# Expert gates broadcast through a DRAM scratch tensor and DMA instead of selection matmuls

A Trainium2 kernel in raw Bass, reviewed for correctness before it was run.

## The reference

~~~python
import numpy as np
import jax
import jax.numpy as jnp
def _softmax(x, axis=-1):
    return jax.nn.softmax(x, axis=axis)
def _gelu(x):
    return jax.nn.gelu(x, approximate=True)
def _silu(x):
    return jax.nn.silu(x)
def _sigmoid(x):
    return jax.nn.sigmoid(x)
def _layernorm(x, axis=-1, eps=1e-05):
    m = jnp.mean(x, axis=axis, keepdims=True)
    v = jnp.var(x, axis=axis, keepdims=True)
    return (x - m) / jnp.sqrt(v + eps)
def _scatter_add(tgt, idx, src, axis=0):
    return tgt.at[idx].add(src)
def _segment_sum(src, seg, n):
    return jax.ops.segment_sum(src, seg, n)
kernel_name = 'mk_seq_preln_d1_jaxref_r8_72a439'
def setup_inputs(seed: int=0):
    np.random.seed(seed)
    _w = jnp.asarray
    def _L0_attn_setup():
        import jax, jax.numpy as jnp
        import numpy as np
        B, N, D = (4, 512, 128)
        H, F = (16, 128)
        HD = D // H
        key = jax.random.key(seed)
        k1, k2, k3, k4, k5 = jax.random.split(key, 5)
        x = jax.random.normal(k1, (B, N, D), dtype=jnp.float32)
        W_qkv = jax.random.normal(k2, (3 * D, D), dtype=jnp.float32) * np.sqrt(2.0 / D)
        proj = jax.random.normal(k3, (H, HD, F), dtype=jnp.float32) / np.sqrt(HD)
        W_out = jax.random.normal(k4, (D, D), dtype=jnp.float32) * np.sqrt(2.0 / D)
        b_out = jnp.zeros((D,), dtype=jnp.float32)
        return {'x': x, 'W_qkv': W_qkv, 'proj': proj, 'W_out': W_out, 'b_out': b_out}
    _L0_attn_in = _L0_attn_setup()
    def _L0_ffn_setup():
        import jax, jax.numpy as jnp
        import numpy as np
        EMBED_DIM = 128
        HIDDEN_DIM = 512
        NUM_EXPERTS = 8
        TOP_K = 2
        key = jax.random.key(seed)
        ks = jax.random.split(key, 4)
        std1 = float(np.sqrt(2.0 / EMBED_DIM))
        std2 = float(np.sqrt(2.0 / HIDDEN_DIM))
        x = jax.random.normal(ks[0], (1, 256, EMBED_DIM), dtype=jnp.float32)
        w_router = jax.random.normal(ks[1], (EMBED_DIM, NUM_EXPERTS), dtype=jnp.float32) * 0.02
        w1 = jax.random.normal(ks[2], (NUM_EXPERTS, EMBED_DIM, HIDDEN_DIM), dtype=jnp.float32) * std1
        b1 = jnp.zeros((NUM_EXPERTS, HIDDEN_DIM), dtype=jnp.float32)
        w2 = jax.random.normal(ks[3], (NUM_EXPERTS, HIDDEN_DIM, EMBED_DIM), dtype=jnp.float32) * std2
        b2 = jnp.zeros((NUM_EXPERTS, EMBED_DIM), dtype=jnp.float32)
        return {'x': x, 'w_router': w_router, 'w1': w1, 'b1': b1, 'w2': w2, 'b2': b2}
    _L0_ffn_in = _L0_ffn_setup()
    _d = {'L0_attn_x': _L0_attn_in['x'], 'L0_attn_W_qkv': _L0_attn_in['W_qkv'], 'L0_attn_proj': _L0_attn_in['proj'], 'L0_attn_W_out': _L0_attn_in['W_out'], 'L0_attn_b_out': _L0_attn_in['b_out'], 'L0_ffn_w_router': _L0_ffn_in['w_router'], 'L0_ffn_w1': _L0_ffn_in['w1'], 'L0_ffn_b1': _L0_ffn_in['b1'], 'L0_ffn_w2': _L0_ffn_in['w2'], 'L0_ffn_b2': _L0_ffn_in['b2']}
    _x0 = _d['L0_attn_x']
    _d['L0_attn_x'] = jax.random.normal(jax.random.fold_in(jax.random.key(seed), 1), (8, 256, 128), dtype=_x0.dtype)
    del _x0
    return _d
def reference(L0_attn_x, L0_attn_W_qkv, L0_attn_proj, L0_attn_W_out, L0_attn_b_out, L0_ffn_w_router, L0_ffn_w1, L0_ffn_b1, L0_ffn_w2, L0_ffn_b2):
    def _L0_attn_ref(x, W_qkv, proj, W_out, b_out):
        import jax, jax.numpy as jnp
        import numpy as np
        B, N, D = (4, 512, 128)
        H, F = (16, 128)
        HD = D // H
        b, n, d = x.shape
        qkv = x @ W_qkv.T
        q, k, v = jnp.split(qkv, 3, axis=-1)
        reshp = lambda t: t.reshape(b, n, H, HD).transpose(0, 2, 1, 3)
        q, k, v = (reshp(q), reshp(k), reshp(v))
        q_p = jax.nn.elu(jnp.einsum('bhnd,hdf->bhnf', q, proj)) + 1.0
        k_p = jax.nn.elu(jnp.einsum('bhnd,hdf->bhnf', k, proj)) + 1.0
        kv = jnp.einsum('bhnf,bhnd->bhfd', k_p, v)
        attn = jnp.einsum('bhnf,bhfd->bhnd', q_p, kv)
        k_sum = k_p.sum(axis=2)
        z = 1.0 / (jnp.einsum('bhnf,bhf->bhn', q_p, k_sum) + 1e-08)
        attn = attn * z[..., None]
        attn = attn.transpose(0, 2, 1, 3).reshape(b, n, d)
        return attn @ W_out.T + b_out
    def _L0_ffn_ref(x, w_router, w1, b1, w2, b2):
        import jax, jax.numpy as jnp
        import numpy as np
        EMBED_DIM = 128
        HIDDEN_DIM = 512
        NUM_EXPERTS = 8
        TOP_K = 2
        orig_shape = x.shape
        xf = x.reshape(-1, EMBED_DIM)
        logits = xf @ w_router
        probs = jax.nn.softmax(logits, axis=-1)
        topk_w, topk_idx = jax.lax.top_k(probs, TOP_K)
        mask = jax.nn.one_hot(topk_idx, NUM_EXPERTS, dtype=xf.dtype)
        weights = jnp.sum(topk_w[..., None] * mask, axis=1)
        h = jnp.einsum('te,ieh->tih', xf, w1) + b1
        h = jax.nn.gelu(h)
        out = jnp.einsum('tih,ihe->tie', h, w2) + b2
        out = jnp.sum(out * weights[..., None], axis=1)
        return out.reshape(orig_shape)
    x = L0_attn_x
    x = x + _L0_attn_ref(_layernorm(x, axis=-1), L0_attn_W_qkv, L0_attn_proj, L0_attn_W_out, L0_attn_b_out)
    x = x + _L0_ffn_ref(_layernorm(x, axis=-1), L0_ffn_w_router, L0_ffn_w1, L0_ffn_b1, L0_ffn_w2, L0_ffn_b2)
    return x
_drawn_inputs = setup_inputs
def setup_inputs(seed=0):
    import zlib
    import numpy as np
    out = dict(_drawn_inputs(seed))
    spreads = {'L0_attn_b_out': (0.0, 0.1), 'L0_ffn_b1': (0.0, 0.377), 'L0_ffn_b2': (0.0, 0.378)}
    factors = {}
    for name, (base, spread) in spreads.items():
        noise = np.random.default_rng([zlib.crc32(name.encode()), seed]).standard_normal(out[name].shape)
        drawn = base * np.exp(spread * noise) if base else spread * noise
        out[name] = jnp.asarray(drawn.astype(out[name].dtype))
    for name, factor in factors.items():
        out[name] = (out[name] * factor).astype(out[name].dtype)
    return out
~~~

## The kernel before

This version passed the check below.

Parts that the change does not touch are left out, as marked.

~~~python
import math
from contextlib import ExitStack
import concourse.bass as bass
from concourse import mybir
F32 = mybir.dt.float32
F32R = mybir.dt.float32r
U32 = mybir.dt.uint32
ALU = mybir.AluOpType
ACT = mybir.ActivationFunctionType
AX = mybir.AxisListType
P = 128
D = 128
B, N = 8, 256
T = B * N // P
TPB = N // P
H, HD, F = 16, 8, 128
G = 4
HG = H // G
KS = 97
U = 16
RING = 4
FR = 8
SLOT = 16
CH = 4
TC = T // CH
E, HID = 8, 512
C = HID // P
GT = 512
NG = T * P // GT
EPS = 1e-5
GR = 40
LAG = 3
UE = E * C
CONSTS = 6
def build(nc, x, wqkvT, proj3, woT, bout, wr, wcat, b1, b2, ident, expert_no, pick, out):
    with ExitStack() as ctx:
        def sb(name, shape, dt=F32):
            return ctx.enter_context(nc.sbuf_tensor(name, shape, dt))
        def ps(name, shape):
            return ctx.enter_context(nc.psum_tensor(name, shape, F32))
        def sem(name):
            return ctx.enter_context(nc.semaphore(name))
        ident_s = sb("ident_s", [P, P])
        wqkvT_s = sb("wqkvT_s", [D, 3 * D])
        woT_s = sb("woT_s", [D, D])
# ... lines 46 to 48 left out
        w_raw = sb("w_raw", [P, 2, 2, HID])
        w_hi = sb("w_hi", [P, 2, E, HID], F32R)
        w_lo = sb("w_lo", [P, 2, E, HID], F32R)
        b1_s = sb("b1_s", [P, E, C])
        b2_s = sb("b2_s", [D, E])
        expert_no_s = sb("expert_no_s", [P, E])
        pick_st = sb("pick_st", [GR, E * P], F32R)
        half_neg = sb("half_neg", [P, TC])
        euler = sb("euler", [P, (GT // P) * E])
        warm = sb("warm", [P, 1])
        x_all = sb("x_all", [P, T, D])
        stats = sb("stats", [P, T, 6])
        mv = sb("mv", [P, T, 2])
# ... lines 62 to 64 left out
        v_all = sb("v_all", [P, T, D])
        v_z = sb("v_z", [P, 2, TPB, H, 2 * SLOT])
        stack = sb("stack", [KS, 2, G, 2, N], F32R)
        exps = sb("exps", [P, RING, 512])
        feats = sb("feats", [P, FR, 512])
        xn = feats[:, 0:2, :].rearrange("p k (j d) -> p k j d", d=D)
        proj_raw = feats[0:KS, 4:8, :].rearrange("p a n -> p (a n)")
        xnT = exps[:, 0:2, :]
        pick_raw = exps[0:GR, 2:4, :].rearrange("p a n -> p (a n)")
        kvT = sb("kvT", [P, 2 * F])
        kv_z = sb("kv_z", [F, H, 2 * SLOT])
        atT = sb("atT", [P, 2 * N])
        rden = sb("rden", [P, TPB * H])
        attn = sb("attn", [P, TPB, D])
        attnT = sb("attnT", [D, N])
        stats2 = sb("stats2", [P, TPB, 6])
        mv2 = sb("mv2", [P, TPB, 2])
        rstd2 = sb("rstd2", [P, TPB])
        x1_cur = sb("x1_cur", [P, 2, TPB, D])
        xn2 = sb("xn2", [P, TPB, D])
        xn2T = v_all[:].rearrange("p t d -> p (t d)")
        lmax = sb("lmax", [P, T])
        lexp = sb("lexp", [P, T, E])
        lsum = sb("lsum", [P, T])
        probs = sb("probs", [P, T, E])
        top8 = sb("top8", [P, T, 8])
        topi = sb("topi", [P, T, 8], U32)
        topf = sb("topf", [P, T, 2])
        chosen = sb("chosen", [P, 2, T, E])
        gate = sb("gate", [P, T, GR])
        res = sb("res", [P, GT // P, D])
        gel = feats[:, 0:4, :]
        acc = feats[:, 4, :]
        gated = feats[:, 6:8, :]
        gate_w = exps[:, 0:2, :]
        gate_g = stack[0:GR, 0].rearrange("p g s n -> p (g s n)").rearrange("p (g n) -> p g n", n=GT)
        gel_hi = qk_hi[:, 0, :].rearrange("p (a n) -> p a n", n=GT)
        gel_lo = qk_lo[:, 0, :].rearrange("p (a n) -> p a n", n=GT)
        x_hi = qk_hi[:, 1, :].rearrange("p (g n) -> p g n", n=GT)
        x_lo = qk_lo[:, 1, :].rearrange("p (g n) -> p g n", n=GT)
        feat_ps = ps("feat_ps", [P, RING, 512])
        kv_ps = ps("kv_ps", [P, 512])
        at_ps = ps("at_ps", [P, 512])
        mix_ps = ps("mix_ps", [P, 512])
        x_ps = ps("x_ps", [P, 512])
        consts_in = sem("consts_in")
        first_in = sem("first_in")
        ones_in = sem("ones_in")
        projw_in = sem("projw_in")
        pick_in = sem("pick_in")
        w_in = [sem("w_in_even"), sem("w_in_odd")]
        x_in = [sem("x_in_first"), sem("x_in_rest")]
        pool_set = sem("pool_set")
        proj_split = sem("proj_split")
        ln_stats = sem("ln_stats")
        ln_mv = sem("ln_mv")
# ... lines 121 to 155 left out
        xn2T_sb = sem("xn2T_sb")
        logit_mm = sem("logit_mm")
        route = sem("route")
        lexp_done = sem("lexp_done")
        whi_done = sem("whi_done")
        wlo_done = sem("wlo_done")
        pick_done = sem("pick_done")
        xhi_done = sem("xhi_done")
        xlo_done = sem("xlo_done")
        gates_done = sem("gates_done")
        shifted = sem("shifted")
        gateT_ps = sem("gateT_ps")
        gateT_hi = sem("gateT_hi")
        gateT_lo = sem("gateT_lo")
        hid_mm = sem("hid_mm")
        gelu_done = sem("gelu_done")
        ghi_act = sem("ghi_act")
        ghi_dve = sem("ghi_dve")
        glo_done = sem("glo_done")
        down_mm = sem("down_mm")
        wb_mm = sem("wb_mm")
        wb_sb = sem("wb_sb")
        gated_done = sem("gated_done")
        acc_done = sem("acc_done")
        back_ps = sem("back_ps")
        res_done = sem("res_done")
        stored = sem("stored")
        pe_met = sem("pe_met")
        dve_met = sem("dve_met")
        pool_met = sem("pool_met")
        sp_met = sem("sp_met")
        stack_in = [sem("stack_in_even"), sem("stack_in_odd")]
        stack_first = [sem(f"stack_first_{g}") for g in range(G)]
        logits_at = ((0, T - GT // P, kv_ps), (T - GT // P, T, at_ps))
        def is_first(b):
            return isinstance(b, int) and b == 0
        block = ctx.enter_context(nc.Block())
        @block.sync
        def _(sp):
            xt = x.rearrange("(t p) d -> p t d", p=P)
            sp.dma_start(x_all[:, 0:TC, :], xt[:, 0:TC, :]).then_inc(x_in[0], 16)
            sp.dma_start(ident_s[:], ident).then_inc(first_in, 16)
            sp.dma_start(wqkvT_s[:], wqkvT).then_inc(first_in, 16)
            sp.dma_start(x_all[:, TC:T, :], xt[:, TC:T, :]).then_inc(x_in[1], 16)
            sp.dma_start(proj_raw, proj3).then_inc(projw_in, 16)
            sp.dma_start(pick_raw, pick).then_inc(pick_in, 16)
            for k in range(2):
                sp.dma_start(w_raw[:, k, :, :], wcat[k]).then_inc(w_in[k], 16)
            hi_v = qk_hi[:].bitcast(F32).rearrange("p s (b n) -> p s b n", n=N)
            lo_v = qk_lo[:].bitcast(F32).rearrange("p s (b n) -> p s b n", n=N)
            st = stack[:].bitcast(F32)
            def stack_batch(b, k, hi_rows, lo_rows):
                for g in range(G):
                    there = stack_first[g] if is_first(b) else stack_in[k]
                    rows = slice(32 * g, 32 * g + 32)
                    for at, src in ((0, hi_rows), (32, lo_rows), (64, hi_rows)):
                        sp.dma_start(st[at:at + 32, k, g, :, :], src[rows]).then_inc(there, 16)
            sp.dma_start(woT_s[:], woT).then_inc(consts_in, 16)
            sp.dma_start(bout_s[:], bout).then_inc(consts_in, 16)
            sp.dma_start(wr_s[:], wr).then_inc(consts_in, 16)
            sp.dma_start(expert_no_s[:], expert_no).then_inc(consts_in, 16)
            sp.dma_start(b1_s[:], b1).then_inc(consts_in, 16)
            sp.dma_start(b2_s[:], b2).then_inc(consts_in, 16)
            sp.wait_ge(proj_split, 1)
            for k in range(2):
# ... lines 221 to 224 left out
            for b in range(2):
                stack_batch(b, b, hi_v[:, :, b, :], lo_v[:, :, b, :])
            wcat_v = wcat.rearrange("(i k) p w n -> i k p w n", k=2)
            hi_k = qk_hi[:].bitcast(F32).rearrange("p s (i k n) -> p s i k n", n=N, k=2)
            lo_k = qk_lo[:].bitcast(F32).rearrange("p s (i k n) -> p s i k n", n=N, k=2)
            with sp.Fori(1, B // 2) as i:
                for k in range(2):
                    sp.wait_ge(feat_mm, i * (2 * U) + (k - 1) * U)
                    sp.sem_inc(sp_met)
                    sp.wait_ge(hi_done, i + 1)
                    sp.sem_inc(sp_met)
                    sp.wait_ge(lo_done, i + 1)
                    sp.sem_inc(sp_met)
                    stack_batch(i, k, hi_k[:, :, i, k, :], lo_k[:, :, i, k, :])
                    sp.wait_ge(wlo_done, i * 2 + (k - 1))
                    sp.sem_inc(sp_met)
                    sp.dma_start(w_raw[:, k, :, :], wcat_v[i, k]).then_inc(w_in[k], 16)
            ot = out.rearrange("(g t p) d -> g p t d", p=P, t=GT // P)
            for g in range(NG):
                sp.wait_ge(res_done, g + 1)
                sp.dma_start(ot[g], res[:]).then_inc(stored, 16)
                sp.wait_ge(stored, 16 * (g + 1))
        def batches(eng, body):
            body(0, 0, 0, True, False, False)
            body(1, 1, 0, True, True, False)
            with eng.Fori(0, B // 2 - 1) as i:
                body(i * 2 + 2, 0, i + 1, True, True, True)
                body(i * 2 + 3, 1, i + 1, True, True, True)
        GATES_AT = {0: 0, 18: 1, 22: 2, 26: 3}
        def gate_bank(q):
            return kv_ps if q == 0 else at_ps
        def wide_bank(g):
            return kv_ps if is_first(g) else at_ps
        def groups(eng, body):
            body(0, True, False)
            body(1, True, True)
            with eng.Fori(2, NG) as g:
                body(g, True, True)
            body(NG, False, True)
        x1_v = x_all[:].rearrange("p (b j) d -> p b (j d)", j=TPB)
        xn2T_v = xn2T.rearrange("p (b n) -> p b n", n=N)
        @block.gpsimd
        def _(pool):
            pool.memset(half_neg[:], -0.5).then_inc(pool_set, 1)
            pool.memset(euler[:], math.e).then_inc(pool_set, 1)
            for c in range(CH):
                ts = slice(c * TC, (c + 1) * TC)
                pool.wait_ge(ln_mv, TC * (c + 1))
                pool.tensor_scalar(rstd[:, ts], mv[:, ts, 1], EPS, None, ALU.add).then_inc(ln_veps, 1)
                pool.wait_ge(ln_veps, c + 1)
                pool.wait_ge(pool_set, 1)
                pool.tensor_tensor(rstd[:, ts], rstd[:, ts], half_neg[:], ALU.pow).then_inc(ln_rstd, 1)
            pool.memset(v_z[:], 0.0).then_inc(pool_set, 1)
            pool.memset(kv_z[:], 0.0).then_inc(pool_set, 1)
            pool.wait_ge(pool_set, 3)
            ones_at = v_z[:].rearrange("p k j (s l h) c -> p l (k j s) h c", s=2, l=2)
            for l in range(2):
                pool.memset(ones_at[:, l, :, :, SLOT * l + HD], 1.0).then_inc(pool_set, 1)
            v_src = v_all[:].rearrange("p (b j) (s l h d) -> p b l (j s) h d", j=TPB, s=2, l=2, h=HG)
            def body(b, k, r, units, tail, norm):
# ... lines 285 to 293 left out
                if norm:
# ... lines 295 to 299 left out
                    pool.wait_ge(l2_veps, b - 1)
                    pool.tensor_tensor(rstd2[:], rstd2[:], half_neg[:, 0:TPB], ALU.pow).then_inc(l2_rstd, 1)
                    pool.wait_ge(l2_rstd, b - 1)
                    pool.sem_inc(pool_met)
                    for j in range(TPB):
                        pool.tensor_scalar(xn2[:, j, :], x1_cur[:, k, j, :], mv2[:, j, 0:1], rstd2[:, j:j + 1],
                                           ALU.subtract, ALU.mult).then_inc(l2_xn, 1)
                    pool.tensor_copy(x1_v[:, b - 2, :], x1_cur[:, k].rearrange("p j d -> p (j d)")).then_inc(x1_kept, 1)
                if is_first(b):
                    pool.wait_ge(consts_in, 16 * CONSTS)
                    pool.wait_ge(ln_xn, T)
                    pool.tensor_tensor(x_all[:], x_all[:],
                                       bout_s[:].rearrange("p (o d) -> p o d", o=1).to_broadcast((P, T, D)),
                                       ALU.add).then_inc(xb_done, 1)
                    pool.memset(gate[:], 0.0).then_inc(pool_set, 1)
                if units:
                    pool.wait_ge(whi_done, b * 2 + 2)
                    pool.tensor_tensor(w_lo[:, :, b, :], w_raw[:, k, :, :], w_hi[:, :, b, :].bitcast(F32),
                                       ALU.subtract).then_inc(wlo_done, 1)
            batches(pool, body)
            def x_lo_of(g):
                pool.wait_ge(xhi_done, g + 1)
                pool.tensor_tensor(x_lo[:, g, :], xn2T[:, g * GT:(g + 1) * GT], x_hi[:, g, :].bitcast(F32),
                                   ALU.subtract).then_inc(xlo_done, 1)
            x_lo_of(0)
            body(B, 0, B // 2, False, True, True)
            body(B + 1, 1, B // 2, False, False, True)
            x_lo_of(1)
            x_lo_of(2)
            def sum_experts(g):
                for e in range(1, E):
                    n = 7 * g + (e - 1)
                    if is_first(g) and e == 3:
# ... lines 333 to 336 left out
                        x_lo_of(3)
                    pool.wait_ge(gated_done, g * E + (e + 1))
                    if not (isinstance(g, int) and g == 0 and e == 1):
                        pool.wait_ge(acc_done, n)
# ... lines 341 to 345 left out
        def _(dve):
            def stats_of(c):
                for t in range(c * TC, (c + 1) * TC):
                    dve.bn_stats(stats[:, t, :], x_all[:, t, :]).then_inc(ln_stats, 1)
                dve.wait_ge(ln_stats, (c + 1) * TC)
                for t in range(c * TC, (c + 1) * TC):
                    dve.bn_aggr(mv[:, t, :], stats[:, t, :]).then_inc(ln_mv, 1)
            def norm_of(c):
# ... lines 354 to 356 left out
                for j in range(TC):
                    t = c * TC + j
                    dve.tensor_scalar(xn[:, c % 2, j, :], x_all[:, t, :], mv[:, t, 0:1], rstd[:, t:t + 1],
                                      ALU.subtract, ALU.mult).then_inc(ln_xn, 1)
            def lo_of(c):
                dve.wait_ge(hi_done, c + 1)
                cs = slice(c * TC * P, (c + 1) * TC * P)
                dve.tensor_tensor(qk_lo[:, :, cs], feat_ps[:, 2 * (c % 2):2 * (c % 2) + 2, :],
                                  qk_hi[:, :, cs].bitcast(F32), ALU.subtract).then_inc(lo_done, 1)
            dve.wait_ge(x_in[0], 16)
            stats_of(0)
# ... lines 368 to 376 left out
            dve.tensor_tensor(proj_st[64:96, :], proj_raw[64:96, :], proj_st[64:96, :].bitcast(F32),
                              ALU.subtract).then_inc(proj_split, 1)
            norm_of(3)
            for c in range(1, CH):
# ... lines 381 to 398 left out
            def attn_of(b):
                dve.wait_ge(rden_done, b + 1)
                dve.tensor_tensor(attn[:].rearrange("p j (h d) -> p (j h) d", d=HD), by_head[:, :, 0:HD],
                                  rden[:].rearrange("p (t o) -> p t o", o=1).to_broadcast((P, TPB * H, HD)),
                                  ALU.mult).then_inc(attn_done, 1)
            def x1_of(b, k):
                dve.wait_ge(y_mm, b + 1)
                dve.tensor_tensor(x1_cur[:, k].rearrange("p j d -> p (j d)"), mix_ps[:, 0:TPB * D], x1_v[:, b, :],
                                  ALU.add).then_inc(x1_done, 1)
            def body(b, k, r, units, tail, norm):
                for u in range(U):
                    dve.wait_ge(exp_done, b * U + (u + 1))
# ... lines 411 to 440 left out
            def shifted_of(r):
                t0, t1, bank = logits_at[r]
                lg = bank[:, 0:(t1 - t0) * E].rearrange("p (t e) -> p t e", e=E)
                dve.wait_ge(logit_mm, t1)
                link(dve.tensor_reduce(lmax[:, t0:t1], lg, AX.X, ALU.max))
                dve.tensor_tensor(lexp[:, t0:t1, :], lg, over_experts(lmax[:, t0:t1], t1 - t0),
                                  ALU.subtract).then_inc(shifted, 1)
            def probs_of(r):
                t0, t1, _ = logits_at[r]
# ... lines 450 to 452 left out
                link(dve.tensor_tensor(probs[:, t0:t1, :], lexp[:, t0:t1, :],
                                       over_experts(lsum[:, t0:t1], t1 - t0), ALU.mult))
            def largest_of(t0, t1):
                for t in range(t0, t1):
                    ins = dve.max(top8[:, t, :], probs[:, t, :])
                link(ins)
                for t in range(t0, t1):
                    ins = dve.max_index(topi[:, t, :], top8[:, t, :], probs[:, t, :])
                link(ins)
                link(dve.tensor_copy(topf[:, t0:t1, :], topi[:, t0:t1, 0:2]))
            def gates_of(t0, t1):
                en = expert_no_s[:].rearrange("p (o e) -> p o e", o=1).to_broadcast((P, t1 - t0, E))
                for c in range(2):
                    link(dve.tensor_tensor(chosen[:, c, t0:t1, :], en,
                                           topf[:, t0:t1, c:c + 1].to_broadcast((P, t1 - t0, E)), ALU.is_equal))
                link(dve.tensor_tensor(chosen[:, 0, t0:t1, :], chosen[:, 0, t0:t1, :], chosen[:, 1, t0:t1, :],
                                       ALU.add))
                dve.wait_ge(pool_set, 7)
                for a in (0, 32):
                    dve.tensor_tensor(gate[:, t0:t1, a:a + E], probs[:, t0:t1, :], chosen[:, 0, t0:t1, :],
                                      ALU.mult).then_inc(gates_done, 1)
            shifted_of(0)
            probs_of(0)
            largest_of(0, 4)
            gates_of(0, 4)
            den_of(B - 1)
            rden_of(B - 1)
            attn_of(B - 1)
            x1_g = x_all[:].rearrange("p (g t) d -> p g (t d)", t=GT // P)
            def body(g, units, tail):
                for u in range(UE):
# ... lines 484 to 496 left out
                    if is_first(g) and u == 20:
                        probs_of(1)
                    if is_first(g) and u == 21:
                        largest_of(12, 16)
                    if is_first(g) and u == 22:
                        gates_of(12, 16)
                    if is_first(g) and u - 1 in GATES_AT:
                        q = GATES_AT[u - 1]
                        dve.wait_ge(gateT_hi, q + 1)
                        dve.tensor_tensor(gate_g[32:GR, q, :], gate_bank(q)[32:GR, :],
                                          gate_g[32:GR, q, :].bitcast(F32), ALU.subtract).then_inc(gateT_lo, 1)
                    if units:
                        if c % 2 == 1:
                            dve.wait_ge(gelu_done, g * UE + (u + 1))
                            if not (isinstance(g, int) and g == 0 and u < 4):
                                dve.wait_ge(down_mm, g * UE + (u - 3))
                            dve.tensor_copy(gel_hi[:, c, :], gel[:, c, :]).then_inc(ghi_dve, 1)
                            dve.wait_ge(ghi_dve, g * (UE // 2) + (u // 2 + 1))
                        else:
                            dve.wait_ge(ghi_act, g * (UE // 2) + (u // 2 + 1))
                        dve.tensor_tensor(gel_lo[:, c, :], gel[:, c, :], gel_hi[:, c, :].bitcast(F32),
                                          ALU.subtract).then_inc(glo_done, 1)
                    if u % C == 3 and (units or u == 3) and not (u == 3 and not tail):
                        q = (u - 7) // C
                        ee, n = q % E, g * E + q
                        dve.wait_ge(down_mm, g * UE + (C * q + C))
                        dve.wait_ge(wb_sb, n + 1)
                        if ee == 0:
                            if tail:
                                dve.wait_ge(back_ps, g)
                        elif not (isinstance(g, int) and g == 0 and ee < 3):
                            dve.wait_ge(acc_done, g * 7 + {1: 0, 2: -1, 7: -2}.get(ee, ee - 2))
                        dve.scalar_tensor_tensor(out=acc if ee == 0 else gated[:, ee % 2, :],
                                                 in0=(x_ps, mix_ps)[ee % 2][:], scalar=b2_s[:, ee:ee + 1],
                                                 in1=gate_w[:, ee % 2, :], op0=ALU.add, op1=ALU.mult
                                                 ).then_inc(gated_done, 1)
                    if tail and u == 9:
                        dve.wait_ge(back_ps, g)
                        if isinstance(g, int) and g == 1:
                            dve.wait_ge(x1_kept, B)
                        else:
                            dve.wait_ge(stored, g * 16 - 16)
                        dve.tensor_tensor(res[:].rearrange("p t d -> p (t d)"), kv_ps[:], x1_g[:, g - 1, :],
                                          ALU.add).then_inc(res_done, 1)
            groups(dve, body)
        @block.scalar
        def _(act):
            def xnT_of(c):
                act.wait_ge(xnT_ps, c + 1)
                if c >= 2:
                    act.wait_ge(v_mm, c - 1)
                act.copy(xnT[:, c % 2, :], x_ps[:]).then_inc(xnT_sb, 1)
            def hi_of(c):
                act.wait_ge(qk_mm, c + 1)
                act.copy(qk_hi[:, :, c * TC * P:(c + 1) * TC * P],
                         feat_ps[:, 2 * (c % 2):2 * (c % 2) + 2, :]).then_inc(hi_done, 1)
            def v_of(c):
                act.wait_ge(v_mm, c + 1)
                act.copy(v_all[:, c * TC:(c + 1) * TC, :],
                         mix_ps[:].rearrange("p (t d) -> p t d", d=D)).then_inc(v_done, 1)
            xnT_of(0)
            act.wait_ge(projw_in, 16)
            act.copy(proj_st[:], proj_raw).then_inc(proj_split, 1)
            act.wait_ge(pick_in, 16)
            act.copy(pick_st[:], pick_raw).then_inc(pick_done, 1)
            act.wait_ge(pick_done, 1)
            for c in range(CH):
                hi_of(c)
                if c + 1 < CH:
                    xnT_of(c + 1)
                v_of(c)
            def atT_of(b):
                act.wait_ge(feat_used, b * U + U)
                act.copy(atT[:], at_ps[:]).then_inc(atT_sb, 1)
            def attnT_of(b):
                act.wait_ge(attnT_ps, b + 1)
                act.copy(attnT[:], at_ps[:, 0:N]).then_inc(attnT_sb, 1)
            def xn2T_of(b):
                act.wait_ge(xn2T_ps, b + 1)
                act.copy(xn2T_v[:, b, :], at_ps[:, N:2 * N]).then_inc(xn2T_sb, 1)
            def body(b, k, r, units, tail, norm):
                for u in range(U):
                    if units:
# ... lines 580 to 586 left out
                    if units and u in (7, 9):
                        w = (u - 7) // 2
                        act.wait_ge(w_in[k], r * 16 + 16)
                        act.copy(w_hi[:, w, b, :], w_raw[:, k, w, :]).then_inc(whi_done, 1)
                    if units and u == 11:
                        act.wait_ge(feat_used, b * U + 8)
                        act.copy(kvT[:], kv_ps[:, 0:2 * F]).then_inc(kvT_sb, 1)
                    if tail and u == 12:
                        attnT_of(b - 1)
                    if units and u == 13:
# ... lines 597 to 601 left out
                        cp.then_inc(kvz_sb, 1)
            act.wait_ge(pool_set, 4)
            batches(act, body)
            def x_hi_of(g):
                act.wait_ge(xn2T_sb, 2 * g + 2)
                act.copy(x_hi[:, g, :], xn2T[:, g * GT:(g + 1) * GT]).then_inc(xhi_done, 1)
            x_hi_of(0)
            t1 = logits_at[0][1]
            act.wait_ge(shifted, 1)
            act.activation(lexp[:, 0:t1, :], lexp[:, 0:t1, :], ACT.Exp).then_inc(lexp_done, 1)
            act.wait_ge(pool_set, 1)
            act.activation(warm[:], half_neg[:, 0:1], ACT.Gelu_apprx_tanh)
            atT_of(B - 1)
            def body(g, units, tail):
                for u in range(UE if units else 0):
                    e, c = u // C, u % C
                    act.wait_ge(hid_mm, g * UE + (u + 1))
                    if not (isinstance(g, int) and g == 0 and u < 4):
                        act.wait_ge(glo_done, g * UE + (u - 3))
                    act.activation(gel[:, c, :], feat_ps[:, c, :], ACT.Gelu_apprx_tanh,
# ... lines 622 to 627 left out
                        xn2T_of(B - 1)
                    if is_first(g) and u in (6, 8, 14):
                        x_hi_of({6: 1, 8: 2, 14: 3}[u])
                    if is_first(g) and u - 1 in GATES_AT:
                        q = GATES_AT[u - 1]
                        act.wait_ge(gateT_ps, q + 1)
                        act.copy(gate_g[:, q, :], gate_bank(q)[0:GR, :]).then_inc(gateT_hi, 1)
                    if c % 2 == 1:
                        act.wait_ge(gelu_done, g * UE + u)
                        if not (isinstance(g, int) and g == 0 and u < 5):
                            act.wait_ge(down_mm, g * UE + (u - 4))
                        act.copy(gel_hi[:, c - 1, :], gel[:, c - 1, :]).then_inc(ghi_act, 1)
                    if c == 3:
                        n = g * E + e
                        act.wait_ge(wb_mm, n + 1)
                        if not (isinstance(g, int) and g == 0 and e < 2):
                            act.wait_ge(gated_done, n - 1)
                        act.copy(gate_w[:, e % 2, :], wide_bank(g)[:]).then_inc(wb_sb, 1)
            groups(act, body)
        @block.tensor
        def _(pe):
            pe.wait_ge(first_in, 32)
            def xnT_of(c):
                pe.wait_ge(ln_xn, TC * (c + 1))
                if c:
                    pe.wait_ge(xnT_sb, c)
                for j in range(TC):
                    mm = pe.transpose(x_ps[:, j * P:(j + 1) * P], xn[:, c % 2, j, :], ident_s[:])
                mm.then_inc(xnT_ps, 1)
            def qk_of(c):
# ... lines 658 to 724 left out
            def xn2T_of(b):
# ... lines 726 to 728 left out
                mm.then_inc(xn2T_ps, 1)
            def body(b, k, r, units, tail, norm):
                if not is_first(b):
                    pe.wait_ge(stack_in[k], r * (12 * 16) + 12 * 16 * k)
                for u in range(U):
# ... lines 734 to 762 left out
                    if tail and u == 14:
                        if isinstance(b, int):
                            pe.wait_ge(consts_in, 16 * CONSTS)
                        y_of(b - 1)
                    if units and u == 15:
                        pe.wait_ge(kvz_sb, b + 1)
                        attn_round(0)
            batches(pe, body)
            def logits_of(r):
                t0, t1, bank = logits_at[r]
                pe.wait_ge(xn2T_sb, t1 // TPB)
                for t in range(t0, t1):
                    mm = pe.matmul(bank[:, (t - t0) * E:(t - t0 + 1) * E], xn2T[:, t * P:(t + 1) * P], wr_s[:],
                                   start=True, stop=True)
                    mm.then_inc(logit_mm, 1)
            logits_of(0)
            pe.wait_ge(feat_done, B * U)
            for g in (1, 2, 3):
                attn_round(g)
            pe.wait_ge(pick_done, 1)
            pe.wait_ge(wlo_done, E)
            def up(g, u):
                e, c = u // C, u % C
                lhs = slice(c * P, (c + 1) * P)
                for i, (w, xs) in enumerate(((w_hi, x_hi), (w_hi, x_lo), (w_lo, x_hi))):
                    mm = pe.matmul(feat_ps[:, c, :], w[:, 0, e, lhs], xs[:, g, :], start=(i == 0), stop=(i == 2))
                mm.then_inc(hid_mm, 1)
            def down(g, u):
                e, c = (u // C) % E, u % C
                n = g * UE + u
                if u % 2:
                    pe.wait_ge(ghi_dve, g * (UE // 2) + (u // 2 + 1))
                else:
                    pe.wait_ge(ghi_act, g * (UE // 2) + (u // 2 + 1))
                pe.wait_ge(glo_done, n + 1)
                if c == 0 and not (isinstance(g, int) and g == 0 and e < 2):
                    pe.wait_ge(gated_done, g * E + u // C - 1)
                if isinstance(n, int) and n == C:
                    pe.wait_ge(x1_done, B)
# ... lines 802 to 806 left out
            def body(g, units, tail):
# ... lines 808 to 810 left out
                for u in range(UE if units else 10):
# ... lines 812 to 826 left out
                    if is_first(g) and u == 11:
                        xn2T_of(B - 1)
                    if is_first(g) and u == 15:
                        logits_of(1)
                    if is_first(g) and u in GATES_AT:
                        q = GATES_AT[u]
                        pe.wait_ge(gates_done, (2, 4, 4, 6)[q])
                        if q == 1:
                            pe.wait_ge(shifted, 2)
                        if q >= 2:
                            pe.wait_ge(gateT_lo, q)
                        for t in range(GT // P):
                            mm = pe.transpose(gate_bank(q)[0:GR, t * P:(t + 1) * P], gate[:, 4 * q + t, :], ident_s[:])
                        mm.then_inc(gateT_ps, 1)
                    if units and u in (3, 5, 9, 13, 17, 21, 25, 29):
                        e = u // C
                        if is_first(g) and e == 0:
                            pe.wait_ge(gateT_lo, 1)
                        else:
                            pe.wait_ge(wb_sb, g * E + e)
                        if tail and e == 0:
                            pe.wait_ge(gateT_lo, NG)
                        pe.sem_inc(pe_met)
                        pe.matmul(wide_bank(g)[:], pick_st[:, e * P:(e + 1) * P], gate_g[:, g, :], start=True,
                                  stop=True).then_inc(wb_mm, 1)
                    if tail and u == 7:
                        pe.wait_ge(acc_done, g * 7)
                        if not (isinstance(g, int) and g == 1):
                            pe.wait_ge(res_done, g - 1)
                        for t in range(GT // P):
                            mm = pe.transpose(kv_ps[:, t * P:(t + 1) * P], acc[:, t * P:(t + 1) * P], ident_s[:])
                        mm.then_inc(back_ps, 1)
            groups(pe, body)
_OUT = (B, N, D)
def kernel(L0_attn_x, L0_attn_W_qkv, L0_attn_proj, L0_attn_W_out, L0_attn_b_out, L0_ffn_w_router,
           L0_ffn_w1, L0_ffn_b1, L0_ffn_w2, L0_ffn_b2):
    import numpy as np
    import concourse.bacc as bacc
    from concourse.bass_utils import run_bass_kernel_spmd
    proj = np.asarray(L0_attn_proj)
    proj3 = np.zeros((3, HG, HD, G, HG, F), proj.dtype)
    for j in range(HG):
        proj3[:, j, :, :, j, :] = proj.reshape(G, HG, HD, F)[:, j].transpose(1, 0, 2)
    pick = np.zeros((GR, E, P), np.float32)
    for e in range(E):
        pick[e, e, :] = pick[32 + e, e, :] = 1.0
    w1 = np.asarray(L0_ffn_w1)
    w2 = np.asarray(L0_ffn_w2).reshape(E, C, P, D).transpose(0, 2, 1, 3).reshape(E, P, C * D)
    arrays = {
        "x": np.asarray(L0_attn_x).reshape(T * P, D),
        "wqkvT": np.asarray(L0_attn_W_qkv).T,
        "proj3": np.concatenate([proj3.reshape(96, H * F), np.ones((1, H * F), proj.dtype)]),
        "woT": np.asarray(L0_attn_W_out).T.reshape(2, 2, HG, HD, D).transpose(0, 2, 1, 3, 4).reshape(D, D),
        "bout": np.tile(np.asarray(L0_attn_b_out).reshape(1, D), (P, 1)),
        "wr": np.asarray(L0_ffn_w_router),
        "wcat": np.stack([w1, w2], axis=2),
        "b1": np.asarray(L0_ffn_b1).reshape(E, C, P).transpose(2, 0, 1),
        "b2": np.asarray(L0_ffn_b2).T,
        "ident": np.eye(P, dtype=np.float32),
        "expert_no": np.tile(np.arange(E, dtype=np.float32), (P, 1)),
        "pick": pick.reshape(GR, E * P),
    }
    arrays = {k: np.ascontiguousarray(v) for k, v in arrays.items()}
    nc = bacc.Bacc("TRN2", target_bir_lowering=False, num_devices=1)
    args = [nc.dram_tensor(k, v.shape, mybir.dt.from_np(v.dtype), kind="ExternalInput").ap() for k, v in arrays.items()]
    out = nc.dram_tensor("out", (T * P, D), F32, kind="ExternalOutput").ap()
    build(nc, *args, out)
    r = run_bass_kernel_spmd(nc, [arrays], core_ids=[0])
    return r.results[0]["out"].reshape(B, N, D)
~~~

## The change

The change takes the widening of the gate rows to 128 partitions off the tensor and scalar engines. The transposed gates are copied once to SBUF in plain fp32 and stored to a DRAM scratch tensor. The sync queue then reads each expert's row back with a stride-0 partition source, straight into the two `gate_w` slots. This removes the selection matrix, the hi/lo split of the gates and a PSUM evacuation per expert, and the output stores are folded into the same per-group loop.

~~~diff
--- before.py
+++ after.py
@@ -27,13 +27,12 @@
 C = HID // P
 GT = 512
 NG = T * P // GT
 EPS = 1e-5
-GR = 40
 LAG = 3
 UE = E * C
 CONSTS = 6
-def build(nc, x, wqkvT, proj3, woT, bout, wr, wcat, b1, b2, ident, expert_no, pick, out):
+def build(nc, x, wqkvT, proj3, woT, bout, wr, wcat, b1, b2, ident, expert_no, gates_dram, out):
     with ExitStack() as ctx:
         def sb(name, shape, dt=F32):
             return ctx.enter_context(nc.sbuf_tensor(name, shape, dt))
         def ps(name, shape):
@@ -51,9 +50,8 @@
         w_lo = sb("w_lo", [P, 2, E, HID], F32R)
         b1_s = sb("b1_s", [P, E, C])
         b2_s = sb("b2_s", [D, E])
         expert_no_s = sb("expert_no_s", [P, E])
-        pick_st = sb("pick_st", [GR, E * P], F32R)
         half_neg = sb("half_neg", [P, TC])
         euler = sb("euler", [P, (GT // P) * E])
         warm = sb("warm", [P, 1])
         x_all = sb("x_all", [P, T, D])
@@ -69,9 +67,8 @@
         feats = sb("feats", [P, FR, 512])
         xn = feats[:, 0:2, :].rearrange("p k (j d) -> p k j d", d=D)
         proj_raw = feats[0:KS, 4:8, :].rearrange("p a n -> p (a n)")
         xnT = exps[:, 0:2, :]
-        pick_raw = exps[0:GR, 2:4, :].rearrange("p a n -> p (a n)")
         kvT = sb("kvT", [P, 2 * F])
         kv_z = sb("kv_z", [F, H, 2 * SLOT])
         atT = sb("atT", [P, 2 * N])
         rden = sb("rden", [P, TPB * H])
@@ -90,15 +87,15 @@
         top8 = sb("top8", [P, T, 8])
         topi = sb("topi", [P, T, 8], U32)
         topf = sb("topf", [P, T, 2])
         chosen = sb("chosen", [P, 2, T, E])
-        gate = sb("gate", [P, T, GR])
+        gate = sb("gate", [P, T, E])
+        gate_T = sb("gate_T", [E, 2, GT])
         res = sb("res", [P, GT // P, D])
         gel = feats[:, 0:4, :]
         acc = feats[:, 4, :]
         gated = feats[:, 6:8, :]
         gate_w = exps[:, 0:2, :]
-        gate_g = stack[0:GR, 0].rearrange("p g s n -> p (g s n)").rearrange("p (g n) -> p g n", n=GT)
         gel_hi = qk_hi[:, 0, :].rearrange("p (a n) -> p a n", n=GT)
         gel_lo = qk_lo[:, 0, :].rearrange("p (a n) -> p a n", n=GT)
         x_hi = qk_hi[:, 1, :].rearrange("p (g n) -> p g n", n=GT)
         x_lo = qk_lo[:, 1, :].rearrange("p (g n) -> p g n", n=GT)
@@ -110,9 +107,9 @@
         consts_in = sem("consts_in")
         first_in = sem("first_in")
         ones_in = sem("ones_in")
         projw_in = sem("projw_in")
-        pick_in = sem("pick_in")
+        gate_in = [sem("gate_in_even"), sem("gate_in_odd")]
         w_in = [sem("w_in_even"), sem("w_in_odd")]
         x_in = [sem("x_in_first"), sem("x_in_rest")]
         pool_set = sem("pool_set")
         proj_split = sem("proj_split")
@@ -158,24 +155,21 @@
         route = sem("route")
         lexp_done = sem("lexp_done")
         whi_done = sem("whi_done")
         wlo_done = sem("wlo_done")
-        pick_done = sem("pick_done")
         xhi_done = sem("xhi_done")
         xlo_done = sem("xlo_done")
         gates_done = sem("gates_done")
         shifted = sem("shifted")
         gateT_ps = sem("gateT_ps")
-        gateT_hi = sem("gateT_hi")
-        gateT_lo = sem("gateT_lo")
+        gateT_sb = sem("gateT_sb")
+        gate_out = sem("gate_out")
         hid_mm = sem("hid_mm")
         gelu_done = sem("gelu_done")
         ghi_act = sem("ghi_act")
         ghi_dve = sem("ghi_dve")
         glo_done = sem("glo_done")
         down_mm = sem("down_mm")
-        wb_mm = sem("wb_mm")
-        wb_sb = sem("wb_sb")
         gated_done = sem("gated_done")
         acc_done = sem("acc_done")
         back_ps = sem("back_ps")
         res_done = sem("res_done")
@@ -188,8 +182,25 @@
         stack_first = [sem(f"stack_first_{g}") for g in range(G)]
         logits_at = ((0, T - GT // P, kv_ps), (T - GT // P, T, at_ps))
         def is_first(b):
             return isinstance(b, int) and b == 0
+        def batches(eng, body):
+            body(0, 0, 0, True, False, False)
+            body(1, 1, 0, True, True, False)
+            with eng.Fori(0, B // 2 - 1) as i:
+                body(i * 2 + 2, 0, i + 1, True, True, True)
+                body(i * 2 + 3, 1, i + 1, True, True, True)
+        GATES_AT = {0: 0, 18: 1, 22: 2, 26: 3}
+        def gate_bank(q):
+            return kv_ps if q == 0 else at_ps
+        def groups(eng, body):
+            body(0, True, False)
+            body(1, True, True)
+            with eng.Fori(2, NG) as g:
+                body(g, True, True)
+            body(NG, False, True)
+        x1_v = x_all[:].rearrange("p (b j) d -> p b (j d)", j=TPB)
+        xn2T_v = xn2T.rearrange("p (b n) -> p b n", n=N)
         block = ctx.enter_context(nc.Block())
         @block.sync
         def _(sp):
             xt = x.rearrange("(t p) d -> p t d", p=P)
@@ -197,9 +208,8 @@
             sp.dma_start(ident_s[:], ident).then_inc(first_in, 16)
             sp.dma_start(wqkvT_s[:], wqkvT).then_inc(first_in, 16)
             sp.dma_start(x_all[:, TC:T, :], xt[:, TC:T, :]).then_inc(x_in[1], 16)
             sp.dma_start(proj_raw, proj3).then_inc(projw_in, 16)
-            sp.dma_start(pick_raw, pick).then_inc(pick_in, 16)
             for k in range(2):
                 sp.dma_start(w_raw[:, k, :, :], wcat[k]).then_inc(w_in[k], 16)
             hi_v = qk_hi[:].bitcast(F32).rearrange("p s (b n) -> p s b n", n=N)
             lo_v = qk_lo[:].bitcast(F32).rearrange("p s (b n) -> p s b n", n=N)
@@ -239,31 +249,33 @@
                     sp.wait_ge(wlo_done, i * 2 + (k - 1))
                     sp.sem_inc(sp_met)
                     sp.dma_start(w_raw[:, k, :, :], wcat_v[i, k]).then_inc(w_in[k], 16)
             ot = out.rearrange("(g t p) d -> g p t d", p=P, t=GT // P)
-            for g in range(NG):
-                sp.wait_ge(res_done, g + 1)
-                sp.dma_start(ot[g], res[:]).then_inc(stored, 16)
-                sp.wait_ge(stored, 16 * (g + 1))
-        def batches(eng, body):
-            body(0, 0, 0, True, False, False)
-            body(1, 1, 0, True, True, False)
-            with eng.Fori(0, B // 2 - 1) as i:
-                body(i * 2 + 2, 0, i + 1, True, True, True)
-                body(i * 2 + 3, 1, i + 1, True, True, True)
-        GATES_AT = {0: 0, 18: 1, 22: 2, 26: 3}
-        def gate_bank(q):
-            return kv_ps if q == 0 else at_ps
-        def wide_bank(g):
-            return kv_ps if is_first(g) else at_ps
-        def groups(eng, body):
-            body(0, True, False)
-            body(1, True, True)
-            with eng.Fori(2, NG) as g:
-                body(g, True, True)
-            body(NG, False, True)
-        x1_v = x_all[:].rearrange("p (b j) d -> p b (j d)", j=TPB)
-        xn2T_v = xn2T.rearrange("p (b n) -> p b n", n=N)
+            gates_v = gates_dram.rearrange("e (g n) -> e g n", n=GT)
+            def gates_out(g):
+                sp.wait_ge(gateT_sb, g + 1)
+                sp.dma_start(gates_v[:, g, :], gate_T[:, g % 2, :]).then_inc(gate_out, 16)
+            def body(g, units, tail):
+                if is_first(g):
+                    gates_out(0)
+                if units:
+                    sp.wait_ge(gate_out, g * 16 + 16)
+                    sp.sem_inc(sp_met)
+                for e in range(E if units else 4):
+                    if units:
+                        if not (isinstance(g, int) and g == 0 and e < 2):
+                            sp.wait_ge(gated_done, g * E + (e - 1))
+                            sp.sem_inc(sp_met)
+                        sp.dma_start(gate_w[:, e % 2, :], gates_v[e:e + 1, g, :].to_broadcast((P, GT))
+                                     ).then_inc(gate_in[e % 2], 16)
+                    if is_first(g) and e >= 5:
+                        gates_out(e - 4)
+                    if tail and e == 3:
+                        sp.wait_ge(res_done, g)
+                        sp.sem_inc(sp_met)
+                        sp.dma_start(ot[g - 1], res[:]).then_inc(stored, 16)
+            groups(sp, body)
+            sp.wait_ge(stored, 16 * NG)
         @block.gpsimd
         def _(pool):
             pool.memset(half_neg[:], -0.5).then_inc(pool_set, 1)
             pool.memset(euler[:], math.e).then_inc(pool_set, 1)
@@ -310,9 +322,8 @@
                     pool.wait_ge(ln_xn, T)
                     pool.tensor_tensor(x_all[:], x_all[:],
                                        bout_s[:].rearrange("p (o d) -> p o d", o=1).to_broadcast((P, T, D)),
                                        ALU.add).then_inc(xb_done, 1)
-                    pool.memset(gate[:], 0.0).then_inc(pool_set, 1)
                 if units:
                     pool.wait_ge(whi_done, b * 2 + 2)
                     pool.tensor_tensor(w_lo[:, :, b, :], w_raw[:, k, :, :], w_hi[:, :, b, :].bitcast(F32),
                                        ALU.subtract).then_inc(wlo_done, 1)
@@ -466,12 +477,10 @@
                     link(dve.tensor_tensor(chosen[:, c, t0:t1, :], en,
                                            topf[:, t0:t1, c:c + 1].to_broadcast((P, t1 - t0, E)), ALU.is_equal))
                 link(dve.tensor_tensor(chosen[:, 0, t0:t1, :], chosen[:, 0, t0:t1, :], chosen[:, 1, t0:t1, :],
                                        ALU.add))
-                dve.wait_ge(pool_set, 7)
-                for a in (0, 32):
-                    dve.tensor_tensor(gate[:, t0:t1, a:a + E], probs[:, t0:t1, :], chosen[:, 0, t0:t1, :],
-                                      ALU.mult).then_inc(gates_done, 1)
+                dve.tensor_tensor(gate[:, t0:t1, :], probs[:, t0:t1, :], chosen[:, 0, t0:t1, :],
+                                  ALU.mult).then_inc(gates_done, 1)
             shifted_of(0)
             probs_of(0)
             largest_of(0, 4)
             gates_of(0, 4)
@@ -499,13 +508,8 @@
                     if is_first(g) and u == 21:
                         largest_of(12, 16)
                     if is_first(g) and u == 22:
                         gates_of(12, 16)
-                    if is_first(g) and u - 1 in GATES_AT:
-                        q = GATES_AT[u - 1]
-                        dve.wait_ge(gateT_hi, q + 1)
-                        dve.tensor_tensor(gate_g[32:GR, q, :], gate_bank(q)[32:GR, :],
-                                          gate_g[32:GR, q, :].bitcast(F32), ALU.subtract).then_inc(gateT_lo, 1)
                     if units:
                         if c % 2 == 1:
                             dve.wait_ge(gelu_done, g * UE + (u + 1))
                             if not (isinstance(g, int) and g == 0 and u < 4):
@@ -519,9 +523,9 @@
                     if u % C == 3 and (units or u == 3) and not (u == 3 and not tail):
                         q = (u - 7) // C
                         ee, n = q % E, g * E + q
                         dve.wait_ge(down_mm, g * UE + (C * q + C))
-                        dve.wait_ge(wb_sb, n + 1)
+                        dve.wait_ge(gate_in[ee % 2], g * (16 * E // 2) + 16 * (q // 2 + 1))
                         if ee == 0:
                             if tail:
                                 dve.wait_ge(back_ps, g)
                         elif not (isinstance(g, int) and g == 0 and ee < 3):
@@ -556,11 +560,8 @@
                          mix_ps[:].rearrange("p (t d) -> p t d", d=D)).then_inc(v_done, 1)
             xnT_of(0)
             act.wait_ge(projw_in, 16)
             act.copy(proj_st[:], proj_raw).then_inc(proj_split, 1)
-            act.wait_ge(pick_in, 16)
-            act.copy(pick_st[:], pick_raw).then_inc(pick_done, 1)
-            act.wait_ge(pick_done, 1)
             for c in range(CH):
                 hi_of(c)
                 if c + 1 < CH:
                     xnT_of(c + 1)
@@ -630,20 +631,16 @@
                         x_hi_of({6: 1, 8: 2, 14: 3}[u])
                     if is_first(g) and u - 1 in GATES_AT:
                         q = GATES_AT[u - 1]
                         act.wait_ge(gateT_ps, q + 1)
-                        act.copy(gate_g[:, q, :], gate_bank(q)[0:GR, :]).then_inc(gateT_hi, 1)
+                        if q >= 2:
+                            act.wait_ge(gate_out, 16 * (q - 1))
+                        act.copy(gate_T[:, q % 2, :], gate_bank(q)[0:E, :]).then_inc(gateT_sb, 1)
                     if c % 2 == 1:
                         act.wait_ge(gelu_done, g * UE + u)
                         if not (isinstance(g, int) and g == 0 and u < 5):
                             act.wait_ge(down_mm, g * UE + (u - 4))
                         act.copy(gel_hi[:, c - 1, :], gel[:, c - 1, :]).then_inc(ghi_act, 1)
-                    if c == 3:
-                        n = g * E + e
-                        act.wait_ge(wb_mm, n + 1)
-                        if not (isinstance(g, int) and g == 0 and e < 2):
-                            act.wait_ge(gated_done, n - 1)
-                        act.copy(gate_w[:, e % 2, :], wide_bank(g)[:]).then_inc(wb_sb, 1)
             groups(act, body)
         @block.tensor
         def _(pe):
             pe.wait_ge(first_in, 32)
@@ -778,9 +775,8 @@
             logits_of(0)
             pe.wait_ge(feat_done, B * U)
             for g in (1, 2, 3):
                 attn_round(g)
-            pe.wait_ge(pick_done, 1)
             pe.wait_ge(wlo_done, E)
             def up(g, u):
                 e, c = u // C, u % C
                 lhs = slice(c * P, (c + 1) * P)
@@ -829,27 +825,16 @@
                     if is_first(g) and u == 15:
                         logits_of(1)
                     if is_first(g) and u in GATES_AT:
                         q = GATES_AT[u]
-                        pe.wait_ge(gates_done, (2, 4, 4, 6)[q])
+                        pe.wait_ge(gates_done, (1, 2, 2, 3)[q])
                         if q == 1:
                             pe.wait_ge(shifted, 2)
                         if q >= 2:
-                            pe.wait_ge(gateT_lo, q)
+                            pe.wait_ge(gateT_sb, q)
                         for t in range(GT // P):
-                            mm = pe.transpose(gate_bank(q)[0:GR, t * P:(t + 1) * P], gate[:, 4 * q + t, :], ident_s[:])
+                            mm = pe.transpose(gate_bank(q)[0:E, t * P:(t + 1) * P], gate[:, 4 * q + t, :], ident_s[:])
                         mm.then_inc(gateT_ps, 1)
-                    if units and u in (3, 5, 9, 13, 17, 21, 25, 29):
-                        e = u // C
-                        if is_first(g) and e == 0:
-                            pe.wait_ge(gateT_lo, 1)
-                        else:
-                            pe.wait_ge(wb_sb, g * E + e)
-                        if tail and e == 0:
-                            pe.wait_ge(gateT_lo, NG)
-                        pe.sem_inc(pe_met)
-                        pe.matmul(wide_bank(g)[:], pick_st[:, e * P:(e + 1) * P], gate_g[:, g, :], start=True,
-                                  stop=True).then_inc(wb_mm, 1)
                     if tail and u == 7:
                         pe.wait_ge(acc_done, g * 7)
                         if not (isinstance(g, int) and g == 1):
                             pe.wait_ge(res_done, g - 1)
@@ -866,11 +851,8 @@
     proj = np.asarray(L0_attn_proj)
     proj3 = np.zeros((3, HG, HD, G, HG, F), proj.dtype)
     for j in range(HG):
         proj3[:, j, :, :, j, :] = proj.reshape(G, HG, HD, F)[:, j].transpose(1, 0, 2)
-    pick = np.zeros((GR, E, P), np.float32)
-    for e in range(E):
-        pick[e, e, :] = pick[32 + e, e, :] = 1.0
     w1 = np.asarray(L0_ffn_w1)
     w2 = np.asarray(L0_ffn_w2).reshape(E, C, P, D).transpose(0, 2, 1, 3).reshape(E, P, C * D)
     arrays = {
         "x": np.asarray(L0_attn_x).reshape(T * P, D),
@@ -883,13 +865,13 @@
         "b1": np.asarray(L0_ffn_b1).reshape(E, C, P).transpose(2, 0, 1),
         "b2": np.asarray(L0_ffn_b2).T,
         "ident": np.eye(P, dtype=np.float32),
         "expert_no": np.tile(np.arange(E, dtype=np.float32), (P, 1)),
-        "pick": pick.reshape(GR, E * P),
     }
     arrays = {k: np.ascontiguousarray(v) for k, v in arrays.items()}
     nc = bacc.Bacc("TRN2", target_bir_lowering=False, num_devices=1)
     args = [nc.dram_tensor(k, v.shape, mybir.dt.from_np(v.dtype), kind="ExternalInput").ap() for k, v in arrays.items()]
     out = nc.dram_tensor("out", (T * P, D), F32, kind="ExternalOutput").ap()
-    build(nc, *args, out)
+    gates_dram = nc.dram_tensor("gates_dram", (E, T * P), F32, kind="Internal").ap()
+    build(nc, *args, gates_dram, out)
     r = run_bass_kernel_spmd(nc, [arrays], core_ids=[0])
     return r.results[0]["out"].reshape(B, N, D)
~~~

## The check

The check is the build for the chip, then a run in the instruction-level simulator with its race detector on. The run must end, and the outputs must be finite and agree with the reference within bounds. The ways it can end:

A. it passes
B. a data race: two accesses to the same memory (SBUF, PSUM or DRAM) that nothing orders, a PSUM bank conflict among them
C. a semaphore race: a wait that different increments can meet, or an increment or clear that is not ordered with a wait and can change what the wait sees
D. deadlock or hang: instructions wait on each other for ever, whether the build finds the cycle, the simulator stops, or the run times out
E. NaN or inf turns up in an output or on the way
F. wrong values: finite, but they differ from the reference by more than the check allows
G. a read of memory that was never written or still holds another tile's data, or an access out of bounds
H. the build refuses the kernel: no space, an operand or instruction that the hardware rules do not allow, or a check of the builder such as low-precision accumulation
I. the chip stops the program with an error

## The review, before the run

**`gate_out`, the riskiest place.** One semaphore counts all four scratch stores, and several of the waits on it use partial counts.
- SP issues `gates_out(0)` and waits `gate_out >= 16` before anything else. That count is unambiguous, and so is ACT's wait of 16 at q=2.
- In group 0, `if is_first(g) and e >= 5: gates_out(e - 4)` issues store 1 at e=5, store 2 at e=6 and store 3 at e=7.
- Between stores 1 and 2, SP waits only on `gated_done >= 5` and `gateT_sb >= 3`. The first needs expert 4's row, whose load was issued before store 1. The second comes from ACT's q=2 copy, which waited only for `gate_out >= 16`. Nothing says store 1 has finished when store 2 starts.
- ACT at q=3 then runs `act.wait_ge(gate_out, 16 * (q - 1))`, that is 32, to protect slot 1 of `gate_T`, which store 1 reads. Sixteen counts come from store 0; the other sixteen can come from store 1, store 2 or a mixture.
- SP in group 1 waits `g*16+16 = 32` with stores 1 to 3 already issued, before reading column 1. Group 2's wait of 48 is open in the same way. Only 64 is a total.

The Trainium skill's page on DMA says completion is not FIFO per issuing engine, and that two DMAs in flight should not share a semaphore when the wait is for one of them. Other streams here follow that: `gate_in`, `w_in` and `x_in` are split, and `stack_first` has one semaphore per g. In simulated time store 1 probably lands several units before store 2, so the values would be right. The ordering is still unproved, and a detector working on order should object at the 32 wait.

**`gate_in`.** Each parity gets four loads per group, 64 counts. DVE waits `g*64 + 16*(q//2+1)`.
- q=0 gives 16, q=6 gives 64, and q=-1 (expert 7 of the previous group) gives g*64. All are right.
- The load for e waits `gated_done >= g*E + e - 1`, so expert e-2 has been consumed. Only one load per semaphore is in flight. Safe.

**`gate_w` over `exps`.** The first load follows `gateT_sb`, from `gateT_ps`, from PE after `feat_done >= B*U`. Every DVE read of `exps` has ended. Safe.

**`gates_done`.** There is now one increment per `gates_of` call. The old thresholds (2,4,4,6) halve to (1,2,2,3). Safe.

**`gate`.** The memset and the `pool_set` 7 wait are gone, but `gates_of` writes all E columns of the tiles that PE transposes. No unwritten read.

**PSUM.**
- q=1 waits `shifted >= 2`; q=2 and q=3 wait `gateT_sb` 2 and 3 before overwriting `at_ps`.
- `kv_ps` is rewritten at group 1, u=7, after PE has seen `gateT_sb >= 3`, so the q=0 copy is done. The wide matmuls no longer use either bank.

**Deadlock.**
- ACT at u=27 needs store 1, which needs DVE at u=19.
- SP at e=7 needs `gated_done` 6, from DVE at u=27, which needs ACT's gelu 27. That gelu is issued before ACT's gate wait.
- The output store at e=3 follows `gated_done >= 8g+2`, from DVE at u=11, after `res` at u=9. No cycle.

**`res` and `stored`.** DVE waits `16(g-1)` before rewriting `res`, and store g waits `res_done >= g`. Only one store is in flight; the final wait of 64 is a total.

**Shapes and numerics.** Scratch column t*128+p matches the token order of `acc`. The [1,512] source broadcasts to 128 partitions. The gates travel as fp32, so accuracy does not fall. The new `gate_T` takes the 4 KiB per partition that `pick_st` gave back.

**Least trust:** the waits on `gate_out` for 32 and 48.

Chances: A 0.19, B 0.09, C 0.63, D 0.02, E 0.01, F 0.01, G 0.01, H 0.03, I 0.01.

Forecast: C

## The result

The version failed with a semaphore race.

~~~text
SemaphoreRace: Activation (I-2241) waits for semaphore $161 gate_out >= 32, which can be met by SP (I-244) (incremented it to 32) and also by SP (I-249) (incremented it to 48): on hardware the wait may pass after either.
~~~

## The repair

A later version passed the same check. Against the failing version:

~~~diff
--- before.py
+++ after.py
@@ -247,18 +247,20 @@
                     sp.sem_inc(sp_met)
                     stack_batch(i, k, hi_k[:, :, i, k, :], lo_k[:, :, i, k, :])
                     sp.wait_ge(wlo_done, i * 2 + (k - 1))
                     sp.sem_inc(sp_met)
                     sp.dma_start(w_raw[:, k, :, :], wcat_v[i, k]).then_inc(w_in[k], 16)
             ot = out.rearrange("(g t p) d -> g p t d", p=P, t=GT // P)
             gates_v = gates_dram.rearrange("e (g n) -> e g n", n=GT)
             def gates_out(g):
                 sp.wait_ge(gateT_sb, g + 1)
+                if g:
+                    sp.wait_ge(gate_out, 16 * g)
                 sp.dma_start(gates_v[:, g, :], gate_T[:, g % 2, :]).then_inc(gate_out, 16)
             def body(g, units, tail):
                 if is_first(g):
                     gates_out(0)
                 if units:
                     sp.wait_ge(gate_out, g * 16 + 16)
                     sp.sem_inc(sp_met)
                 for e in range(E if units else 4):
                     if units:
~~~

## Why

**The fault.** Four scratch stores share one semaphore, `gate_out`. In the failing version nothing after store 0 makes one store finish before the next is issued.

`gates_out(0)` runs first, and SP then waits `gate_out >= 16`, so that count can only come from store 0. The other three come from `if is_first(g) and e >= 5: gates_out(e - 4)` in group 0:

- At e=5 SP issues store 1, which raises the total to 32.
- At e=6 SP waits for `gated_done >= 5`, issues one `gate_w` load, waits for `gateT_sb >= 3`, and issues store 2, which raises the total to 48.

Neither wait at e=6 says that store 1 has landed. Expert 4's gate row was loaded at e=4, before store 1 was issued. The third `gateT_sb` comes from ACT's copy at q=2, and the wait on `gate_out` ahead of that copy is for 16.

ACT reaches q=3 four units after q=2 (`GATES_AT` has 22 and 26). There `act.wait_ge(gate_out, 16 * (q - 1))` asks for 32, so that the copy into `gate_T[:, 1, :]` does not overwrite what store 1 is still reading. Store 2 may already be in flight by then, and the second sixteen counts may come from either store.

**The tool message.** Only q=3 makes Activation wait for 32. From store 1 at I-244, the next calls on SP are a wait, a `sem_inc`, a load, a wait and store 2. That is five steps, which matches I-249 if each call is one instruction.

**The repair.** The added lines are `if g:` and `sp.wait_ge(gate_out, 16 * g)`, placed ahead of the store.

- Store 2 is now issued only after the count has reached 32. With only stores 0 and 1 issued, 32 is their total, so ACT's wait for 32 means that store 1 is complete.
- Store 3 in turn waits for 48.
- For store 1 the new wait asks for 16, which SP had already seen in `body(0, …)`, so it adds nothing there.

This is a cure and not a silencing of the check, because at most one store is in flight and every partial count becomes a total. It also settles SP's own waits `sp.wait_ge(gate_out, g * 16 + 16)` in groups 1 and 2. Those ask for 32 and 48, and both are now passed before store 3 is issued. In the failing version all four stores had been issued by then, so those waits were open in the same way.

No line of the repair is unrelated. One semaphore per `gate_T` slot would also separate stores 1 and 2, since store 3 cannot be issued before ACT's q=3 copy (not run).

**Not settled.** The report names one wait. Whether the detector would have flagged SP's waits for 32 and 48 as well is not shown. Nor is it shown whether any simulated value was wrong.

## On a chip

It could do harm. The code's store shape of 8 rows on both sides gives k = 8 by the Trainium skill's page on DMA, and the SP sequencer then posts the other 8 counts at once, so after store 0 the issue of stores 1 and 2 alone brings `gate_out` to 16 + 8 + 8 = 32 with nothing of store 1 landed. ACT could then overwrite slot 1 of `gate_T` under store 1 and put group 3's gates into group 1's column; the two stores are several units of work apart, so it would need a late store 1, and no run shows it happening.

## The review in hindsight

The forecast was right, and the step that decided it was asking what stands between stores 1 and 2. The review traced both waits at e=6 to their sources and concluded "Nothing says store 1 has finished when store 2 starts." It then named ACT's wait for 32 and the sixteen counts that can come from either store, which is the pair the tool reports.

One point was left short. The review supposed a mixture of landing counts and did not work out k. The store's slowest dimension is E = 8 on both sides. By the DMA page, 8 of each store's 16 counts are therefore posted at issue, so 32 can be reached with no data from store 1 landed. That makes the case stronger and does not change the letter.

## What to carry to other kernels

When several DMAs raise one semaphore and someone waits for a partial total, check that the issuer cannot start a DMA beyond that total before the full count of the DMAs in that total has arrived. One cure is to wait for that total before such an issue, another to give each slot in flight its own semaphore. Trace each wait between two issues back to its source, since waits on other semaphores often say nothing about the earlier DMA's completion. For a DMA from SP or ACT whose slowest dimension of size above 1, on either side, is below 16, part of the count arrives at issue, so a partial total proves even less.
